# A change to a kernel

A Trainium2 kernel in raw Bass. Each change is traced through the code before it is run; then its result is given, and at the end why.

## The inputs

From the reference program:

~~~python
kernel_name = 'mk_gnn_resnorm_d4_gnn_r64_f7ae83'
~~~

The reference program's inputs, by name, type and shape:

~~~text
x: float32 [100000, 128]
src: int32 [50000]
dst: int32 [50000]
edge_attr_3: float32 [50000, 3]
edge_weight: float32 [50000]
L0_gnn_W: float32 [128, 128]
L0_gnn_att: float32 [1, 4, 64]
L0_gnn_bias: float32 [128]
L1_gnn_Wq: float32 [128, 128]
L1_gnn_Wk: float32 [128, 128]
L1_gnn_Wv: float32 [128, 128]
L1_gnn_Wo: float32 [128, 128]
L2_gnn_W0: float32 [128, 128]
L2_gnn_b0: float32 [128]
L2_gnn_W1: float32 [128, 128]
L2_gnn_b1: float32 [128]
L3_gnn_W_up0: float32 [32, 32]
L3_gnn_W_up1: float32 [32, 32]
L3_gnn_mlp_w0: float32 [8, 64]
L3_gnn_mlp_b0: float32 [64]
L3_gnn_mlp_w1: float32 [64, 64]
L3_gnn_mlp_b1: float32 [64]
L3_gnn_mlp_w2: float32 [64, 128]
L3_gnn_mlp_b2: float32 [128]
L3_gnn_W_out0: float32 [64, 32]
L3_gnn_W_out1: float32 [64, 32]
~~~

## The kernel

This version passes the check below. Parts that the changes do not touch are left out, as marked.

~~~python
from contextlib import ExitStack
import concourse.bass as bass
from concourse import mybir
ALU = mybir.AluOpType
ACT = mybir.ActivationFunctionType
F32 = mybir.dt.float32
I32 = mybir.dt.int32
P = 128
N = 100000
E = 50000
D = 128
HEADS = 4
HC = D // HEADS
CHUNKS = 392
EP = CHUNKS * P
SORTN = 65536
SORTF = SORTN // P
G = 8
SUPER = P * G
NSUPER = -(-N // SUPER)
LAST = N - SUPER
BUFS = 4
ITEMS = NSUPER
EIGHTS = CHUNKS // 8
PER_BUF = [-(-(ITEMS - u) // BUFS) for u in range(BUFS)]
# ... lines 26 to 36 left out
EPS = 1e-5
ROW1 = D + 4
# ... lines 39 to 43 left out
T12_Z = EP + N
# ... lines 45 to 53 left out
    def sb(name, shape, dtype=F32):
        return ctx.enter_context(nc.sbuf_tensor(f"{stage}_{name}", shape, dtype))
    def ps(name, shape, dtype=F32):
        return ctx.enter_context(nc.psum_tensor(f"{stage}_{name}", shape, dtype))
    def sem(name):
        owned.append(nc.alloc_semaphore(f"{stage}_{name}"))
        return owned[-1]
    def sems(name):
        return [sem(f"{name}{i}") for i in range(BUFS)]
# ... lines 63 to 67 left out
    count = [0]
    def link(instruction):
        count[0] += 1
        instruction.then_inc(sem, 1)
        engine.wait_ge(sem, count[0])
    return link
def loop_chain_of(engine, sem, t, per):
    count = [0]
    def link(instruction):
        count[0] += 1
        assert count[0] <= per
        instruction.then_inc(sem, 1)
        engine.wait_ge(sem, t * per + count[0])
    return link
def of_item(sems, t, u, back, by=1):
    return sems[(u - back) % BUFS], (t + (u - back) // BUFS) * by + by
def wait_item(engine, sems, t, u, back, by=1):
    if not isinstance(t, int) or BUFS * t + u - back >= 0:
        engine.wait_ge(*of_item(sems, t, u, back, by))
# ... lines 87 to 94 left out
        for f, lag, count in parts:
# ... lines 96 to 108 left out
def per_buf(count):
    return [-(-(count - u) // BUFS) for u in range(BUFS)]
# ... lines 111 to 113 left out
    base = N - P * width if is_item(t, u, count - 1) else t * (BUFS * P * width) + u * (P * width)
# ... lines 115 to 117 left out
def eight(tile, t, u):
    return tile[:, bass.ds(G * BUFS * t + G * u, G)]
def eight_each(tile, t, u):
    return tile[:, :, bass.ds(G * BUFS * t + G * u, G)]
def edge_rows(table, t, u, width=4):
    return table[bass.ds(t * (width * BUFS * P) + u * width * P, width * P), :].rearrange("(j p) d -> p j d", p=P)
def tile_rows(table, t, u, width=4):
    rows = table[bass.ds(t * (width * BUFS * P) + u * width * P, width * P), :]
    return rows.rearrange("(k p j) d -> p k (j d)", p=P, j=4)
def part_rows(table, t, u):
    rows = table[bass.ds(t * (4 * BUFS * P) + u * 4 * P, 4 * P), :]
    return rows.rearrange("(p j) d -> p j d", j=4)[:, :, 0:D]
def as_tile_rows(tile):
    return tile.rearrange("p (k j) d -> p k (j d)", j=4)
def goes_on(K, t, u, width=4):
# ... lines 133 to 138 left out
        sb, ps, sem, sems, owned = stage_makers(nc, ctx, "prep")
# ... lines 140 to 146 left out
        rows = CHUNKS // 4
# ... lines 148 to 328 left out
            dve.tensor_scalar(K["wvo"][:], pw2[:, 3, :], 0.5, None, ALU.mult)
# ... lines 330 to 366 left out
        sb, ps, sem, sems, owned = stage_makers(nc, ctx, "sort")
        xd = [sb(f"xd{u}", [P, 4, D]) for u in range(BUFS)]
        xs = [sb(f"xs{u}", [P, 4, D]) for u in range(BUFS)]
# ... lines 370 to 377 left out
        place = sb("place", [P, SORTF], I32)
# ... lines 379 to 384 left out
        diff = sb("diff", [P, SORTF // 2])
        tpd, tps = [ps(f"tpd{v}", [P, 4, P]) for v in range(2)], [ps(f"tps{v}", [P, 4, P]) for v in range(2)]
        sps = ps("sps", [P, 4, P])
        shift = ps("shift", [P, D])
# ... lines 389 to 399 left out
        run = sb("run", [1, 4 * P])
# ... lines 401 to 405 left out
        norm = norm_of(sb, sems, K["quarter_eps2"], x, [tile[:, :, 0:D] for tile in o] * 2, width=WIDE, bufs=2)
# ... lines 407 to 409 left out
        chain_v, padded, loaded, place_ready = sem("chain_v"), sem("padded"), sem("loaded"), sem("place_ready")
        place_known = sem("place_known")
        records_ready, records_turned, sorted_ready, stored = sem("records_ready"), sem("records_turned"), sem("sorted_ready"), sem("stored")
# ... lines 413 to 616 left out
                dve.tensor_tensor(o[u % 2][:, :, D], norm["sd"][u][:], rs1[u][:], ALU.mult).then_inc(ratio[u], 1)
# ... lines 618 to 659 left out
            def root(t, u):
                act.wait_ge(norm["stats_ready"][u], t + 1)
                wait_item(act, ratio, t, u, 4)
                act.activation(norm["sd"][u][:], norm["mv"][u][:, :, 1], ACT.Sqrt, bias=K["quarter_eps2"][:, 0:1],
                               scale=(1.0 + EPS / 4.0) / D).then_inc(norm["root_ready"][u], 1)
                act.activation(sd1[u][:], norm["mv"][u][:, :, 1], ACT.Sqrt, bias=K["eps"][:, 0:1], scale=1.0 / D).then_inc(second_root[u], 1)
# ... lines 666 to 709 left out
QUARTER = CHUNKS // 4
# ... lines 711 to 726 left out
def turn_by_tensor(pe, turner, ident, first=0, last=None):
# ... lines 728 to 758 left out
def segment_scan(dve, link, turner, seg, kind, out, v, done=0):
# ... lines 760 to 789 left out
        o, carried = out[:, h, :], seg["ccol"][:, h:h + 1]
# ... lines 791 to 798 left out
        sb, ps, sem, sems, owned = stage_makers(nc, ctx, "gsm")
# ... lines 800 to 806 left out
        run = sb("run", [P, HEADS, CHUNKS])
# ... lines 808 to 829 left out
        hp = [ps(f"hp{v}", [P, 4, D]) for v in range(2)]
# ... lines 831 to 834 left out
        norm = norm_of(sb, sems, K["eps2"], y, [tile[:, :, 0:D] for tile in o], width=4)
        loaded, idx_ready, gathered = sem("loaded"), sem("idx_ready"), sems("gathered")
# ... lines 837 to 917 left out
            def root(t, u):
                act.wait_ge(norm["stats_ready"][u], t + 1)
                wait_item(act, ratio, t, u, 4)
                act.activation(norm["sd"][u][:], norm["mv"][u][:, :, 1], ACT.Sqrt, bias=K["eps2"][:, 0:1],
                               scale=(1.0 + EPS) / D).then_inc(norm["root_ready"][u], 1)
                act.activation(sd1[u][:], norm["mv"][u][:, :, 1], ACT.Sqrt, bias=K["eps"][:, 0:1], scale=1.0 / D).then_inc(second_root[u], 1)
            def apply(t, u):
                wait_item(act, out_stored, t, u, 4, 16)
                norm_apply(norm, act, t, u, row_stored)
# ... lines 927 to 976 left out
            def scale(t, u):
                norm_scale(norm, dve, t, u)
                dve.wait_ge(second_root[u], t + 1)
                dve.reciprocal(rs1[u][:], sd1[u][:]).then_inc(inverted[u], 1)
                dve.wait_ge(inverted[u], t + 1)
                wait_item(dve, row_stored, t, u, 4, 16)
                dve.tensor_tensor(o[u][:, :, D], norm["sd"][u][:], rs1[u][:], ALU.mult).then_inc(ratio[u], 1)
# ... lines 984 to 1045 left out
        sb, ps, sem, sems, owned = stage_makers(nc, ctx, "gsu")
        raw = sb("raw", [P, CHUNKS, ROWA])
        v = sb("v", [P, HEADS + 2, CHUNKS])
        run = sb("run", [P, HEADS + 1, CHUNKS])
        quarter = CHUNKS // 4
        rows = sb("rows", [P, HEADS + 2, 4 * P])
        roots = sb("roots", [P, CHUNKS])
        fallback, known, place = sb("fallback", [P, CHUNKS]), sb("known", [P, CHUNKS]), sb("place", [P, CHUNKS])
        where, bits = sb("where", [P, CHUNKS], I32), sb("bits", [P, CHUNKS], I32)
        shift = sb("shift", [P, CHUNKS])
        turned = [ps(f"turned{i}", [P, 4, P]) for i in range(2)]
        turner = turner_of(sb, ps, sem)
        loaded, chain_v, raw_zero = sem("loaded"), sem("chain_v"), sem("raw_zero")
# ... lines 1059 to 1125 left out
            link(dve.tensor_tensor(K["dlastB"][:], K["dinvB"][:], K["lastB"][:], ALU.mult))
# ... lines 1127 to 1150 left out
def norm_of(sb, sems, eps, y, o, width=G, root_degree=None, bufs=BUFS, ps=None):
    norm = {"y": y, "o": o, "eps": eps, "root_degree": root_degree, "width": width, "bufs": bufs}
    for name, shape in [("stats", [P, width, 6]), ("diff", [P, width]), ("mv", [P, width, 2]), ("sd", [P, width]),
                        ("rs", [P, width]), ("nb", [P, width])]:
        norm[name] = [sb(f"{name}{u}", shape) for u in range(BUFS)]
    norm["sums"], norm["squares"] = [tile[:, :, 0] for tile in norm["mv"]], [tile[:, :, 1] for tile in norm["mv"]]
    norm["var"], norm["odd"], norm["gap"] = norm["squares"], None, norm["diff"]
    norm["links"] = 4
    if ps is not None:
        small = ps("small", [P, BUFS, 10 * width])
        norm["stats"] = [small[:, u, 0:6 * width].rearrange("p (g k) -> p g k", k=6) for u in range(BUFS)]
        norm["gap"], norm["sums"], norm["squares"] = [[small[:, u, k * width:(k + 1) * width] for u in range(BUFS)] for k in (6, 7, 8)]
        norm["odd"] = [sb(f"odd{u}", [P, width, 3]) for u in range(BUFS)]
        norm["links"] = 5
        norm["plain"] = [small[:, u, 9 * width:10 * width] for u in range(BUFS)]
    for name in ("stats_ready", "root_ready", "scale_ready", "normed", "chain", "weighted"):
        norm[name] = sems(f"norm_{name}")
    return norm
def norm_measure(norm, dve, t, u, added=None):
    for g in range(norm["width"]):
        bn = dve.bn_stats(norm["stats"][u][:, g, :], norm["y"][u][:, g, :])
    bn.then_inc(norm["chain"][u], 1)
    base = norm["links"] * t
    dve.wait_ge(norm["chain"][u], base + 1)
    even, odd, diff, gap = norm["stats"][u][:, :, 0:3], norm["stats"][u][:, :, 3:6], norm["diff"][u][:], norm["gap"][u][:]
    if norm["odd"] is not None:
        dve.tensor_copy(norm["odd"][u][:], odd).then_inc(norm["chain"][u], 1)
        dve.wait_ge(norm["chain"][u], base + 2)
        base, odd = base + 1, norm["odd"][u]
        dve.tensor_tensor(gap, even[:, :, 1], odd[:, :, 1], ALU.subtract)
    dve.tensor_tensor(diff, even[:, :, 1], odd[:, :, 1], ALU.subtract)
    dve.tensor_tensor(norm["sums"][u], even[:, :, 1], odd[:, :, 1], ALU.add)
    dve.tensor_tensor(norm["squares"][u], even[:, :, 2], odd[:, :, 2], ALU.add).then_inc(norm["chain"][u], 1)
    dve.wait_ge(norm["chain"][u], base + 2)
    dve.scalar_tensor_tensor(out=diff, in0=gap, scalar=D / 4.0, in1=diff, op0=ALU.mult, op1=ALU.mult).then_inc(norm["chain"][u], 1)
    dve.wait_ge(norm["chain"][u], base + 3)
    if added is None:
        dve.tensor_tensor(norm["var"][u], norm["squares"][u], diff, ALU.add).then_inc(norm["stats_ready"][u], 1)
    else:
        dve.tensor_tensor(norm["var"][u], norm["squares"][u], diff, ALU.add).then_inc(added[1], 1)
        dve.wait_ge(added[1], t + 1)
        dve.tensor_tensor(norm["var"][u], norm["var"][u], added[0], ALU.add).then_inc(norm["stats_ready"][u], 1)
def norm_root(norm, act, t, u, bias=None):
    act.wait_ge(norm["stats_ready"][u], t + 1)
    act.activation(norm["sd"][u][:], norm["var"][u], ACT.Sqrt, bias=(bias or norm["eps"])[:, 0:1], scale=1.0 / D).then_inc(norm["root_ready"][u], 1)
def norm_scale(norm, dve, t, u, reused=True, factor=None):
    dve.wait_ge(norm["root_ready"][u], t + 1)
    if reused:
        wait_item(dve, norm["normed"], t, u, 4)
    if norm["root_degree"] is not None:
        dve.tensor_tensor(norm["sd"][u][:], norm["sd"][u][:], norm["root_degree"](t, u), ALU.mult).then_inc(norm["weighted"][u], 1)
        dve.wait_ge(norm["weighted"][u], t + 1)
    if factor is None:
        dve.reciprocal(norm["rs"][u][:], norm["sd"][u][:]).then_inc(norm["chain"][u], 1)
    else:
        dve.reciprocal(norm["plain"][u], norm["sd"][u][:]).then_inc(norm["weighted"][u], 1)
        dve.wait_ge(norm["weighted"][u], t + 1)
        dve.tensor_tensor(norm["rs"][u][:], norm["plain"][u], factor, ALU.mult).then_inc(norm["chain"][u], 1)
    dve.wait_ge(norm["chain"][u], norm["links"] * (t + 1))
    dve.scalar_tensor_tensor(out=norm["nb"][u][:], in0=norm["sums"][u], scalar=-0.5, in1=norm["rs"][u][:],
                             op0=ALU.mult, op1=ALU.mult).then_inc(norm["scale_ready"][u], 1)
def norm_apply(norm, act, t, u, stored, by=16):
    act.wait_ge(norm["scale_ready"][u], t + 1)
    wait_item(act, stored, t, u, norm["bufs"], by)
    for g in range(norm["width"]):
        ac = act.activation(norm["o"][u][:, g, :], norm["y"][u][:, g, :], ACT.Identity,
                            bias=norm["nb"][u][:, g:g + 1], scale=norm["rs"][u][:, g:g + 1])
    ac.then_inc(norm["normed"][u], 1)
def first_layer(nc, A, T, K):
    with ExitStack() as ctx:
        sb, ps, sem, sems, owned = stage_makers(nc, ctx, "l0")
# ... lines 1222 to 1226 left out
        hp = [ps(f"hp{v}", [P, G, D]) for v in range(2)]
        loaded, turned, copied, multiplied = sems("loaded"), sems("turned"), sems("copied"), sems("multiplied")
        shifted, scaled, summed, stored, o_set = sems("shifted"), sems("scaled"), sems("summed"), sems("stored"), sem("o_set")
        norm = norm_of(sb, sems, K["eps"], y, [tile[:, :, 0:D] for tile in o], width=G, ps=ps)
        block = ctx.enter_context(nc.Block())
        @block.sync
        def _(sp):
            def load(t, u):
                wait_item(sp, summed, t, u, 4)
                sp.dma_start(as_tile_rows(x[u][:]), tile_rows(T["xdst"], t, u, G)).then_inc(loaded[u], 16)
            def store(t, u):
                sp.wait_ge(norm["normed"][u], t + 1)
                sp.dma_start(tile_rows(T["t12"][0:EP], t, u, G), as_tile_rows(o[u][:])).then_inc(stored[u], 16)
            pipeline(sp, (load, 0, EIGHTS), (store, 6, EIGHTS))
            for u in range(BUFS):
                sp.wait_ge(stored[u], 16 * per_buf(EIGHTS)[u])
        @block.gpsimd
        def _(pool):
            def shift(t, u):
                pool.wait_ge(turned[u], t + 1)
                pool.tensor_tensor(x[u][:], x[u][:], K["bias0"][:].unsqueeze(1).broadcast_to([P, G, D]), ALU.add).then_inc(shifted[u], 1)
# ... lines 1248 to 1253 left out
        def _(pe):
            def turn(t, u):
                pe.wait_ge(loaded[u], 16 * t + 16)
# ... lines 1257 to 1260 left out
            def multiply(t, u):
                pe.wait_ge(copied[u], t + 1)
                wait_item(pe, scaled, t, u, 2)
                for j in range(G):
                    mm = pe.matmul(hp[u % 2][:, j, :], xT[u % 2][:, j, :], K["wh"][:], start=True, stop=True)
                mm.then_inc(multiplied[u], 1)
            pipeline(pe, (multiply, 1, EIGHTS), (turn, 0, EIGHTS))
        @block.scalar
        def _(act):
            def copy(t, u):
                act.wait_ge(turned[u], t + 1)
                wait_item(act, multiplied, t, u, 2)
                act.copy(xT[u % 2][:], tp[:]).then_inc(copied[u], 1)
            act.wait_ge(o_set, BUFS)
            pipeline(act, (copy, 0, EIGHTS), (lambda t, u: norm_root(norm, act, t, u), 4, EIGHTS), (lambda t, u: norm_apply(norm, act, t, u, stored), 5, EIGHTS))
        @block.vector
        def _(dve):
            def scale(t, u):
                dve.wait_ge(multiplied[u], t + 1)
                wait_item(dve, norm["normed"], t, u, 4)
                dve.tensor_tensor(y[u][:].rearrange("p j (a c) -> p j a c", a=HEADS),
                                  hp[u % 2][:].rearrange("p j (a c) -> p j a c", a=HEADS),
                                  eight_each(K["totB"], t, u)[:, 0:HEADS].rearrange("p a j -> p j a").unsqueeze(3).broadcast_to([P, G, HEADS, HC]),
                                  ALU.mult).then_inc(scaled[u], 1)
            def measure(t, u):
                dve.wait_ge(summed[u], t + 1)
                norm_measure(norm, dve, t, u)
            for u in range(BUFS):
                dve.memset(o[u][:, :, D:ROW1], 1.0).then_inc(o_set, 1)
            pipeline(dve, (measure, 4, EIGHTS), (scale, 2, EIGHTS), (lambda t, u: norm_scale(norm, dve, t, u), 4, EIGHTS))
    end_stage(nc, owned)
# ... lines 1292 to 1302 stand in the diff
            if s >= lag and (s - lag) % every == 0 and (s - lag) // every < count:
                f((s - lag) // every)
# ... lines 1305 to 1329 stand in the diff
        carried = sb("carried", [ROWS, 4])
        fade = [sb(f"fade{v}", [P, 1]) for v in range(2)]
        start = sb("start", [P, 1])
# ... lines 1333 to 1348 stand in the diff
        def _(pool):
            for q in range(ITEMS):
                if q >= RING:
# ... lines 1352 to 1358 stand in the diff
            def load(q):
                if q >= BUFS:
                    sp.wait_ge(turned, q - BUFS + 1)
                sp.dma_start(xd[q % BUFS][:], part_rows(T["t12"][0:EP], q // BUFS, q % BUFS)).then_inc(loaded[q % BUFS], 16)
            def load_flags(b):
                if b >= 2:
                    sp.wait_ge(soft_v, V_STEPS * (b - 1))
                for side in range(2):
                    line = T["cont"][0:1, b * ROWS * P + side:(b + 1) * ROWS * P + side]
                    sp.dma_start(flags[b % 2][:, side, :], line.rearrange("a (c p) -> (a c) p", p=P)).then_inc(flags_loaded[b % 2], 16)
            def load_goes(q):
# ... lines 1370 to 1387 stand in the diff
                pe.wait_ge(loaded[q % BUFS], 16 * (q // BUFS) + 16)
                if q >= 1:
                    pe.wait_ge(copied, q)
                for j in range(4):
                    tr = pe.transpose(tp[:, j, :], xd[q % BUFS][:, j, :], K["ident"][:])
                tr.then_inc(turned, 1)
            def multiply(q):
                pe.wait_ge(copied, q + 1)
                if q >= 2:
                    pe.wait_ge(dotted, q - 1)
                for j in range(4):
                    mm = pe.matmul(qp[q % 2][:, j, :], xdT[q % 2][:, j, :], K["wqk"][:], start=True, stop=True)
                mm.then_inc(multiplied, 1)
            def turn_weighted(q):
                pe.wait_ge(weighted, q + 1)
                if q >= 2:
                    pe.wait_ge(scanned, q - 1)
                for j in range(4):
                    tr = pe.transpose(wtp[q % 2][:, j, :], xw[q % 2][:, j, :], K["ident"][:])
# ... lines 1407 to 1423 stand in the diff
                pe.transpose(small[0:ROWS, 0:P], block_scores[b % 2][:], K["ident"][:]).then_inc(soft_p, 1)
            def turn_tops(b):
                pe.wait_ge(soft_v, V_STEPS * b + 2)
                column_to_row(small[0:1, 0:ROWS], ahead[:, P - 1:P])
                column_to_row(small[0:1, ROWS:2 * ROWS], back[:, 0:1]).then_inc(soft_p, 1)
            def turn_carried_tops(b):
                pe.wait_ge(soft_v, V_STEPS * b + 3)
                row_to_column(small[0:ROWS, 0:1], top_ahead[0:1, 0:ROWS])
                row_to_column(small[0:ROWS, 1:2], top_back[0:1, 1:ROWS + 1]).then_inc(soft_p, 1)
            def turn_sums(b):
                pe.wait_ge(soft_v, V_STEPS * b + 5)
                pe.matmul(small[:, 2 * P:2 * P + 1], ones[:], e[0:1, P:P + 1], start=True, stop=True)
                column_to_row(small[0:1, 0:ROWS], run[:, P - 1:P]).then_inc(soft_p, 1)
            def turn_carried_sums(b):
                pe.wait_ge(soft_v, V_STEPS * b + 6)
                row_to_column(small[0:ROWS, 0:1], sums[0:1, 0:ROWS]).then_inc(soft_p, 1)
# ... lines 1440 to 1452 stand in the diff
                act.wait_ge(turned, q + 1)
                if q >= 2:
                    act.wait_ge(multiplied, q - 1)
                act.copy(xdT[q % 2][:], tp[:]).then_inc(copied, 1)
            def weight(q):
                act.wait_ge(soft_v, V_STEPS * (q // BLOCK + 1))
                if q >= 2:
# ... lines 1460 to 1497 stand in the diff
                dve.tensor_scalar(cuts[:], now[:], -1.0, BIG, ALU.add, ALU.mult)
                dve.tensor_tensor_scan(joined[:, 0, :], now[:, 0, :], zeros[:], 1.0, ALU.mult, ALU.add)
                link(dve.tensor_tensor_scan(joined[:, 1, ::-1], now[:, 1, ::-1], zeros[:], 1.0, ALU.mult, ALU.add))
                dve.tensor_scalar(unjoined[:], joined[:], -1.0, BIG, ALU.add, ALU.mult).then_inc(soft_v, 1)
            def scan_tops(b):
                dve.wait_ge(soft_p, P_STEPS * b + 1)
                dve.wait_ge(soft_v, V_STEPS * b + 1)
                link(dve.tensor_copy(row_joined[:].rearrange("a k c -> a (k c)"), small[0:1, P:P + 2 * ROWS]))
                link(dve.tensor_scalar(row_unjoined[:], row_joined[:], -1.0, BIG, ALU.add, ALU.mult))
                link(dve.tensor_copy(scores[:], small[0:ROWS, 0:P]))
                dve.tensor_tensor_scan(ahead[:], cuts[:, 0, :], scores[:], -BIG, ALU.add, ALU.max)
                dve.tensor_tensor_scan(back[:, ::-1], cuts[:, 1, ::-1], scores[:, ::-1], -BIG, ALU.add, ALU.max).then_inc(soft_v, 1)
            def scan_row_tops(b):
                dve.wait_ge(soft_p, P_STEPS * b + 2)
                if b:
                    link(dve.tensor_copy(top_ahead[:, 0:1], top_ahead[:, ROWS:ROWS + 1]))
                dve.tensor_tensor_scan(top_ahead[:, 1:ROWS + 1], row_unjoined[:, 0, :], small[0:1, 0:ROWS], top_ahead[:, 0:1], ALU.add, ALU.max)
                dve.tensor_tensor_scan(top_back[:, ROWS - 1::-1], row_unjoined[:, 1, ::-1], small[0:1, 2 * ROWS - 1:ROWS - 1:-1], -BIG,
                                       ALU.add, ALU.max).then_inc(soft_v, 1)
            def shift(b):
                dve.wait_ge(soft_p, P_STEPS * b + 3)
                dve.wait_ge(soft_v, V_STEPS * b + 3)
                link(dve.tensor_copy(carried[:, 0:2], small[0:ROWS, 0:2]))
                dve.scalar_tensor_tensor(out=ahead[:], in0=unjoined[:, 0, :], scalar=carried[:, 0:1], in1=ahead[:], op0=ALU.add, op1=ALU.max)
                link(dve.scalar_tensor_tensor(out=back[:], in0=unjoined[:, 1, :], scalar=carried[:, 1:2], in1=back[:], op0=ALU.add, op1=ALU.max))
                link(dve.tensor_tensor(top[:], ahead[:], back[:], ALU.max))
                dve.tensor_tensor(shifted[:, 0:P], scores[:], top[:], ALU.subtract)
                dve.tensor_scalar(shifted[0:1, P:P + 1], top_ahead[:, 0:1], top[0:1, 0:1], 0.0, ALU.subtract, ALU.min).then_inc(soft_v, 1)
            def scan_sums(b):
                dve.wait_ge(exped, b + 1)
                dve.tensor_tensor_scan(run[:], flags[b % 2][:, 0, :], e[:, 0:P], 0.0, ALU.mult, ALU.add).then_inc(soft_v, 1)
            def scan_row_sums(b):
                dve.wait_ge(soft_p, P_STEPS * b + 4)
                dve.tensor_copy(fade[b % 2][:], small[:, 2 * P:2 * P + 1])
# ... lines 1532 to 1547 stand in the diff
                if q >= BUFS:
                    dve.wait_ge(att_made, q - BUFS + 1)
                if q >= 1:
                    dve.wait_ge(scanned, q)
                first = sc[(q - 1) % BUFS][:, 4 * P - 1:4 * P]
                if q and q % BLOCK == 0:
                    link(dve.tensor_tensor(start[:], first, fade[q // BLOCK % 2][:], ALU.mult))
                    first = start[:]
# ... lines 1556 to 1579 stand in the diff
            dve.memset(top_ahead[:], -BIG)
            dve.memset(top_back[:], -BIG)
# ... lines 1582 to 1592 stand in the diff
        sb, ps, sem, sems, owned = stage_makers(nc, ctx, "gs0")
        xs = [sb(f"xs{u}", [P, 4, ROW1]) for u in range(BUFS)]
        own = [sb(f"own{u}", [P, 4, D]) for u in range(BUFS)]
        sc = [sb(f"sc{u}", [P, 4 * P]) for u in range(BUFS)]
        line = [sb(f"line{u}", [P, 4 * P]) for u in range(BUFS)]
        y = [sb(f"y{u}", [P, 4 * P]) for u in range(BUFS)]
        zT = [sb(f"zT{u}", [P, 4 * P]) for u in range(BUFS)]
        o = [sb(f"o{u}", [P, 4, D]) for u in range(BUFS)]
# ... lines 1601 to 1603 left out
        hp = [ps(f"hp{v}", [P, 4, D]) for v in range(2)]
        gathered, own_loaded = sems("gathered"), sems("own_loaded")
        turned, scanned, lifted, taken = sems("turned"), sems("scanned"), sems("lifted"), sems("taken")
        line_loaded, z_ready, multiplied = sems("line_loaded"), sems("z_ready"), sems("multiplied")
        ready, stored, zero_set = sems("ready"), sems("stored"), sem("zero_set")
        goes_loaded, cont_loaded = sems("goes_loaded"), sem("cont_loaded")
# ... lines 1610 to 1620 left out
        def _(sp):
            def load(t, u):
                wait_item(sp, scanned, t, u, 4)
                wait_item(sp, turned, t, u, 4)
                sp.dma_start(own[u][:], part_rows(T["t12"][T12_Z:T12_Z + EP], t, u)).then_inc(own_loaded[u], 16)
            def load_goes(t, u):
                wait_item(sp, scanned, t, u, 4)
                line_of = T["cont"][0:1, bass.ds(t * (4 * BUFS * P) + u * 4 * P, 4 * P)]
                sp.dma_start(goes[u][:], line_of.broadcast_to([P, 4 * P])).then_inc(goes_loaded[u], 16)
# ... lines 1630 to 1633 left out
            def store(t, u):
                sp.wait_ge(ready[u], t + 1)
                sp.dma_start(tile_rows(T["z1"][0:EP], t, u), as_tile_rows(o[u][:])).then_inc(stored[u], 16)
            pipeline(sp, (load, 0), (load_goes, 0), (load_line, 1), (store, 9))
            for u in range(BUFS):
                sp.wait_ge(stored[u], 16 * PER_BUF[u])
            sp.wait_ge(cont_loaded, 64)
        @block.tensor
        def _(pe):
            def turn(t, u):
                pe.wait_ge(gathered[u], 64 * t + 64)
                pe.wait_ge(own_loaded[u], 16 * t + 16)
# ... lines 1646 to 1649 left out
            def lift(t, u):
                pe.wait_ge(scanned[u], t + 1)
                wait_item(pe, taken, t, u, 2)
                pe.matmul(zp[u % 2][:], K["w0"][:], sc[u][:], start=True, stop=True).then_inc(lifted[u], 1)
            def multiply(t, u):
                pe.wait_ge(z_ready[u], t + 1)
                wait_item(pe, ready, t, u, 2)
                for j in range(4):
                    mm = pe.matmul(hp[u % 2][:, j, :], zT[u][:, j * P:(j + 1) * P], K["w1"][:], start=True, stop=True)
                mm.then_inc(multiplied[u], 1)
            pipeline(pe, (multiply, 5), (lift, 2), (turn, 0))
        @block.scalar
        def _(act):
# ... lines 1663 to 1666 left out
            def scale(t, u):
                act.wait_ge(multiplied[u], t + 1)
                wait_item(act, stored, t, u, 4, 16)
                for j in range(4):
                    ac = act.activation(o[u][:, j, :], hp[u % 2][:, j, :], ACT.Copy, scale=K["dlast2B"][:, bass.ds(4 * BUFS * t + 4 * u + j, 1)])
                ac.then_inc(ready[u], 1)
# ... lines 1673 to 1677 left out
        def _(dve):
            def scan(t, u):
# ... lines 1680 to 1696 left out
def gcn_second(nc, A, T, K):
    with ExitStack() as ctx:
        sb, ps, sem, sems, owned = stage_makers(nc, ctx, "gs1")
        xs = [sb(f"xs{u}", [P, 4, D]) for u in range(BUFS)]
        own = [sb(f"own{u}", [P, 4, D]) for u in range(BUFS)]
        x2 = [sb(f"x2{u}", [P, 4, D]) for u in range(BUFS)]
        r = [sb(f"r{u}", [P, 4, D]) for u in range(BUFS)]
        root = [sb(f"root{u}", [4, P]) for u in range(BUFS)]
        blocks = sb("blocks", [4, 4, D])
        sc = [sb(f"sc{u}", [P, 4 * P]) for u in range(BUFS)]
# ... lines 1707 to 1709 left out
        hp = [ps(f"hp{v}", [P, 4, D]) for v in range(2)]
        gathered, own_loaded, x_loaded, root_loaded = sems("gathered"), sems("own_loaded"), sems("x_loaded"), sems("root_loaded")
        lifted = sems("lifted")
        turned, scanned, multiplied, summed = sems("turned"), sems("scanned"), sems("multiplied"), sems("summed")
        stored, zero_set, o_set, blocks_zero, blocks_set, degree_added = sems("stored"), sem("zero_set"), sem("o_set"), sem("blocks_zero"), sem("blocks_set"), sems("degree_added")
        norm = norm_of(sb, sems, K["eps"], y, [tile[:, :, 0:D] for tile in o], width=4)
# ... lines 1716 to 1726 left out
        def _(sp):
# ... lines 1728 to 1730 left out
            def load_own(t, u):
                wait_item(sp, turned, t, u, 4)
                sp.dma_start(as_tile_rows(own[u][:]), tile_rows(T["z1"][0:EP], t, u)).then_inc(own_loaded[u], 16)
# ... lines 1734 to 1739 left out
            def store(t, u):
                sp.wait_ge(norm["normed"][u], t + 1)
                sp.dma_start(tile_rows(T["x3"][0:EP], t, u), as_tile_rows(o[u][:])).then_inc(stored[u], 16)
# ... lines 1743 to 1746 left out
        def _(pe):
            def turn(t, u):
# ... lines 1749 to 1754 left out
            def multiply(t, u):
# ... lines 1756 to 1759 left out
                for j in range(4):
                    mm = pe.matmul(hp[u % 2][:, j, :], lhsT=sc[u][:, j * P:(j + 1) * P], rhs=K["ident"][:], start=False, stop=(j == 3), is_transpose=True)
# ... lines 1762 to 1800 left out
        sb, ps, sem, sems, owned = stage_makers(nc, ctx, "mss")
        xs = [sb(f"xs{u}", [P, 4, ROW1]) for u in range(BUFS)]
# ... lines 1803 to 1805 left out
        sc = [sb(f"sc{u}", [P, 4 * P]) for u in range(BUFS)]
# ... lines 1807 to 1815 left out
        hp, wp = ps("hp", [P, 4, P]), ps("wp", [P, 4, D])
# ... lines 1817 to 1825 left out
        reduced, combined, scattered, zero_set = sems("reduced"), sems("combined"), sems("scattered"), sem("zero_set")
        norm = norm_of(sb, sems, K["eps"], y, o, width=4)
# ... lines 1828 to 1975 left out
    T = {}
# ... lines 1977 to 1992 left out
    K = {}
# ... lines 1994 to 2002 left out
        K[n] = sb(n, [P, 1])
    for n in ("dstB", "lastB", "ids", "dinvB", "dinv2B", "dsqrtB", "dlastB", "dlast2B", "degepsB"):
        K[n] = sb(n, [P, CHUNKS])
    K["rhatB"] = sb("rhatB", [P, 3, CHUNKS])
    for n in ("src_idx", "dst_idx", "scat_idx", "idx_a", "idx_b"):
        K[n] = sb(n, [P, CHUNKS], I32)
# ... lines 2009 to 2011 left out
    T = tables(nc, shown)
# ... lines 2013 to 2015 left out
        sb = stage_makers(nc, ctx, "kept")[0]
        K = kept(sb)
# ... lines 2018 to 2049 left out
~~~

## The check

Each version is built for the chip and then run in the instruction-level simulator with its race detector on. The run must end, and the outputs must be finite and agree with the reference within bounds. A version can fail by a data race, a semaphore race, a deadlock, NaN or inf, wrong values, a read of memory that it has not written, or a refusal by the build. The simulator fills memory that was never written with NaN and refuses most reads of bytes that still belong to an earlier tile.

## Change 1, to the kernel above

~~~diff
--- before.py
+++ after.py
@@ -1292,11 +1292,14 @@
 BLOCK = 7
 BLOCKS = ITEMS // BLOCK
 ROWS = 4 * BLOCK
-RING = 20
-PAIRS = ITEMS // 2
+RING = 3 * BLOCK
+QUAD = 4
+QUADS = -(-ITEMS // QUAD)
 FIRST_STEP = BLOCK + 1
 WEIGHT_LAG = FIRST_STEP + 8
-assert BLOCKS * BLOCK == ITEMS and PAIRS * 2 == ITEMS
+MEASURE_LAG = WEIGHT_LAG + 3 + QUAD
+APPLY_LAG = MEASURE_LAG + 2
+assert BLOCKS * BLOCK == ITEMS
 def in_slots(*parts):
     for s in range(max(lag + every * (count - 1) for _, lag, every, count in parts) + 1):
         for f, lag, every, count in parts:
@@ -1305,25 +1308,28 @@
 def attention(nc, A, T, K):
     with ExitStack() as ctx:
         sb, ps, sem, sems, owned = stage_makers(nc, ctx, "att")
-        xs = [sb(f"xs{r}", [P, 4, ROW1]) for r in range(RING)]
+        xs = sb("xs", [P, RING, 4, ROW1])
         xd = [sb(f"xd{u}", [P, 4, D]) for u in range(BUFS)]
         xdT = [sb(f"xdT{v}", [P, 4, P]) for v in range(2)]
         prod = [sb(f"prod{v}", [P, 4, D]) for v in range(2)]
-        four_scores = [sb(f"fs{u}", [P, 4]) for u in range(BUFS)]
+        block_dots = [sb(f"bd{v}", [P, ROWS]) for v in range(2)]
         block_scores = [sb(f"bs{v}", [P, ROWS]) for v in range(2)]
         xw = [sb(f"xw{v}", [P, 4, D]) for v in range(2)]
         sc = [sb(f"sc{u}", [P, 4 * P]) for u in range(BUFS)]
         goes = [sb(f"goes{u}", [P, 4 * P], mybir.dt.uint8) for u in range(BUFS)]
-        own = [sb(f"own{u}", [P, G, ROW1]) for u in range(BUFS)]
-        y = [sb(f"y{u}", [P, G, D]) for u in range(BUFS)]
-        o = [sb(f"o{v}", [P, G, ROW1]) for v in range(2)]
-        kB, wB, rdB = sb("kB", [P, CHUNKS]), sb("wB", [P, CHUNKS]), sb("rdB", [P, CHUNKS])
+        own = [sb(f"own{u}", [P, 4, ROW1]) for u in range(BUFS)]
+        y = [sb(f"y{v}", [P, 4 * QUAD, D]) for v in range(2)]
+        o = [sb(f"o{u}", [P, 4, ROW1]) for u in range(BUFS)]
+        stats = [sb(f"stats{v}", [P, 4 * QUAD, 6]) for v in range(2)]
+        diff, sums_of, var = [[sb(f"{name}{v}", [P, 4 * QUAD]) for v in range(2)] for name in ("diff", "total", "var")]
+        sd, rs, nb = [[sb(f"{name}{v}", [P, 4 * QUAD]) for v in range(2)] for name in ("sd", "rs", "nb")]
+        wB, rdB = sb("wB", [P, CHUNKS]), sb("rdB", [P, CHUNKS])
         flags = [sb(f"flags{v}", [ROWS, 2, P], mybir.dt.uint8) for v in range(2)]
         zeros, ones = sb("zeros", [ROWS, P]), sb("ones", [1, P])
         cuts, joined, unjoined = sb("cuts", [ROWS, 2, P]), sb("joined", [ROWS, 2, P]), sb("unjoined", [ROWS, 2, P])
         scores, ahead, back, top = sb("scores", [ROWS, P]), sb("ahead", [ROWS, P]), sb("back", [ROWS, P]), sb("top", [ROWS, P])
         shifted, e = sb("shifted", [ROWS, P + 1]), sb("e", [ROWS, P + 1])
-        run, rden = sb("run", [ROWS, P]), sb("rden", [ROWS, P])
+        run = sb("run", [ROWS, P])
         row_joined, row_unjoined = sb("row_joined", [1, 2, ROWS]), sb("row_unjoined", [1, 2, ROWS])
         top_ahead, top_back, sums = sb("top_ahead", [1, ROWS + 1]), sb("top_back", [1, ROWS + 1]), sb("sums", [1, ROWS + 1])
         last_sum = sb("last_sum", [1, 1])
@@ -1333,16 +1339,16 @@
         tp = ps("tp", [P, 4, P])
         qp = [ps(f"qp{v}", [P, 4, D]) for v in range(2)]
         wtp = [ps(f"wtp{v}", [P, 4, P]) for v in range(2)]
-        hp = ps("hp", [P, 4, D])
+        hp = [ps(f"hp{v}", [P, 4, D]) for v in range(2)]
         small = ps("soft", [P, 4 * P])
-        loaded, own_loaded, goes_loaded, stored, applied = sems("loaded"), sems("own_loaded"), sems("goes_loaded"), sems("stored"), sems("applied")
+        loaded, own_loaded, goes_loaded, stored = sems("loaded"), sems("own_loaded"), sems("goes_loaded"), sems("stored")
         gathered = [sem(f"gathered{r}") for r in range(RING)]
         flags_loaded = [sem(f"flags_loaded{v}") for v in range(2)]
         turned, copied, multiplied, dotted, kept = sem("turned"), sem("copied"), sem("multiplied"), sem("dotted"), sem("kept")
         soft_v, soft_p, exped = sem("soft_v"), sem("soft_p"), sem("exped")
         weighted, weight_turned, scanned, att_made, combined = sem("weighted"), sem("weight_turned"), sem("scanned"), sem("att_made"), sem("combined")
         chain_v, o_set = sem("chain_v"), sem("o_set")
-        norm = norm_of(sb, sems, K["quarter_eps"], y, [tile[:, :, 0:D] for tile in o] * 2, width=G, bufs=2, ps=ps)
+        counted, measured, rooted, scale_made, applied = sem("counted"), sem("measured"), sem("rooted"), sem("scale_made"), sem("applied")
         block = ctx.enter_context(nc.Block())
         V_STEPS, P_STEPS = 8, 6
         @block.gpsimd
@@ -1352,7 +1358,7 @@
                     pool.wait_ge(weighted, q - RING + 1)
                 for j in range(4):
                     c = 4 * q + j
-                    pool.indirect_dma_start(xs[q % RING][:, j, :], None, T["t12"][0:EP + N],
+                    pool.indirect_dma_start(xs[:, q % RING, j, :], None, T["t12"][0:EP + N],
                                             bass.IndirectOffsetOnAxis(K["idx_a"][:, c:c + 1], 0)).then_inc(gathered[q % RING], 16)
         @block.sync
         def _(sp):
@@ -1370,18 +1376,18 @@
                 if q >= BUFS:
                     sp.wait_ge(scanned, q - BUFS + 1)
                 sp.dma_start(goes[q % BUFS][:], T["cont"][0:1, q * 4 * P:(q + 1) * 4 * P].broadcast_to([P, 4 * P])).then_inc(goes_loaded[q % BUFS], 16)
-            def load_own(p):
-                if p >= BUFS:
-                    sp.wait_ge(combined, 2 * (p - BUFS) + 2)
-                sp.dma_start(as_tile_rows(own[p % BUFS][:]), tile_rows(T["t12"][0:EP], p // BUFS, p % BUFS, G)).then_inc(own_loaded[p % BUFS], 16)
-            def store(p):
-                t, u = p // BUFS, p % BUFS
-                sp.wait_ge(applied[u], t + 1)
-                sp.dma_start(tile_rows(T["t12"][T12_Z:T12_Z + EP], t, u, G), as_tile_rows(o[u % 2][:])).then_inc(stored[u], 16)
+            def load_own(q):
+                if q >= BUFS:
+                    sp.wait_ge(combined, q - BUFS + 1)
+                sp.dma_start(as_tile_rows(own[q % BUFS][:]), tile_rows(T["t12"][0:EP], q // BUFS, q % BUFS)).then_inc(own_loaded[q % BUFS], 16)
+            def store(q):
+                t, u = q // BUFS, q % BUFS
+                sp.wait_ge(applied, q + 1)
+                sp.dma_start(tile_rows(T["t12"][T12_Z:T12_Z + EP], t, u), as_tile_rows(o[u][:])).then_inc(stored[u], 16)
             in_slots((load, 0, 1, ITEMS), (load_flags, 3, BLOCK, BLOCKS), (load_goes, WEIGHT_LAG - 2, 1, ITEMS),
-                     (load_own, WEIGHT_LAG - 2, 2, PAIRS), (store, WEIGHT_LAG + 7, 2, PAIRS))
+                     (load_own, WEIGHT_LAG - 1, 1, ITEMS), (store, APPLY_LAG + 1, 1, ITEMS))
             for u in range(BUFS):
-                sp.wait_ge(stored[u], 16 * per_buf(PAIRS)[u])
+                sp.wait_ge(stored[u], 16 * PER_BUF[u])
         @block.tensor
         def _(pe):
             def turn(q):
@@ -1407,17 +1413,17 @@
                 tr.then_inc(weight_turned, 1)
             def attend(q):
                 pe.wait_ge(scanned, q + 1)
-                if q >= 1:
-                    pe.wait_ge(combined, q)
-                for j in range(4):
-                    mm = pe.matmul(hp[:, j, :], sc[q % BUFS][:, j * P:(j + 1) * P], K["wvo"][:], start=True, stop=True)
+                if q >= 2:
+                    pe.wait_ge(combined, q - 1)
+                for j in range(4):
+                    mm = pe.matmul(hp[q % 2][:, j, :], sc[q % BUFS][:, j * P:(j + 1) * P], K["wvo"][:], start=True, stop=True)
                 mm.then_inc(att_made, 1)
             def column_to_row(out, column):
                 return pe.transpose(out, column, K["ident"][0:ROWS, 0:ROWS])
             def row_to_column(out, row):
                 return pe.transpose(out, row, K["ident"][0:1, 0:1])
             def turn_scores(b):
-                pe.wait_ge(kept, BLOCK * (b + 1))
+                pe.wait_ge(kept, b + 1)
                 pe.wait_ge(soft_v, V_STEPS * b + 1)
                 column_to_row(small[0:1, P:P + ROWS], joined[:, 0, P - 1:P])
                 column_to_row(small[0:1, P + ROWS:P + 2 * ROWS], joined[:, 1, 0:1])
@@ -1440,13 +1446,12 @@
             def turn_weights(b):
                 pe.wait_ge(soft_v, V_STEPS * b + 7)
                 column_to_row(small[:, 0:ROWS], e[:, 0:P])
-                column_to_row(small[:, ROWS:2 * ROWS], rden[:]).then_inc(soft_p, 1)
-            pe.wait_ge(o_set, 3)
-            in_slots((turn_weights, FIRST_STEP + 7, BLOCK, BLOCKS), (turn_scores, FIRST_STEP + 1, BLOCK, BLOCKS),
-                     (turn_tops, FIRST_STEP + 2, BLOCK, BLOCKS), (turn_carried_tops, FIRST_STEP + 3, BLOCK, BLOCKS),
-                     (turn_sums, FIRST_STEP + 5, BLOCK, BLOCKS), (turn_carried_sums, FIRST_STEP + 6, BLOCK, BLOCKS),
-                     (attend, WEIGHT_LAG + 2, 1, ITEMS), (multiply, 1, 1, ITEMS), (turn, 0, 1, ITEMS),
-                     (turn_weighted, WEIGHT_LAG, 1, ITEMS))
+                column_to_row(small[:, ROWS:2 * ROWS], run[:]).then_inc(soft_p, 1)
+            pe.wait_ge(o_set, BUFS + 1)
+            in_slots((turn_scores, FIRST_STEP + 1, BLOCK, BLOCKS), (turn_tops, FIRST_STEP + 2, BLOCK, BLOCKS),
+                     (turn_carried_tops, FIRST_STEP + 3, BLOCK, BLOCKS), (turn_sums, FIRST_STEP + 5, BLOCK, BLOCKS),
+                     (turn_carried_sums, FIRST_STEP + 6, BLOCK, BLOCKS), (turn_weights, FIRST_STEP + 7, BLOCK, BLOCKS),
+                     (attend, WEIGHT_LAG + 2, 1, ITEMS), (multiply, 1, 1, ITEMS), (turn, 0, 1, ITEMS), (turn_weighted, WEIGHT_LAG, 1, ITEMS))
         @block.scalar
         def _(act):
             def copy(q):
@@ -1460,38 +1465,43 @@
                     act.wait_ge(weight_turned, q - 1)
                 for j in range(4):
                     c = 4 * q + j
-                    ac = act.activation(xw[q % 2][:, j, :], xs[q % RING][:, j, 0:D], ACT.Copy, scale=wB[:, c:c + 1])
+                    ac = act.activation(xw[q % 2][:, j, :], xs[:, q % RING, j, 0:D], ACT.Copy, scale=wB[:, c:c + 1])
                 ac.then_inc(weighted, 1)
             def exponents(b):
                 act.wait_ge(soft_v, V_STEPS * b + 4)
                 act.activation(e[:], shifted[:], ACT.Exp).then_inc(exped, 1)
-            def root(p):
-                norm_root(norm, act, p // BUFS, p % BUFS)
-            def apply(p):
-                t, u = p // BUFS, p % BUFS
-                act.wait_ge(norm["scale_ready"][u], t + 1)
-                wait_item(act, stored, t, u, 2, 16)
-                for j in range(G):
-                    ac = act.activation(o[u % 2][:, j, 0:D], y[u][:, j, :], ACT.Identity, bias=norm["nb"][u][:, j:j + 1], scale=norm["rs"][u][:, j:j + 1])
-                ac.then_inc(applied[u], 1)
-            act.wait_ge(o_set, 3)
-            in_slots((exponents, FIRST_STEP + 4, BLOCK, BLOCKS), (weight, WEIGHT_LAG, 1, ITEMS), (copy, 0, 1, ITEMS),
-                     (root, WEIGHT_LAG + 4, 2, PAIRS), (apply, WEIGHT_LAG + 5, 2, PAIRS))
+            def root(k):
+                act.wait_ge(measured, k + 1)
+                act.activation(sd[k % 2][:], var[k % 2][:], ACT.Sqrt, bias=K["quarter_eps"][:, 0:1], scale=1.0 / D).then_inc(rooted, 1)
+            def apply(q):
+                k, base, u = q // QUAD, 4 * (q % QUAD), q % BUFS
+                act.wait_ge(scale_made, k + 1)
+                wait_item(act, stored, q // BUFS, u, 4, 16)
+                for j in range(4):
+                    g = base + j
+                    ac = act.activation(o[u][:, j, 0:D], y[k % 2][:, g, :], ACT.Identity, bias=nb[k % 2][:, g:g + 1], scale=rs[k % 2][:, g:g + 1])
+                ac.then_inc(applied, 1)
+            act.wait_ge(o_set, BUFS + 1)
+            in_slots((weight, WEIGHT_LAG, 1, ITEMS), (copy, 0, 1, ITEMS), (root, MEASURE_LAG, QUAD, QUADS),
+                     (apply, APPLY_LAG, 1, ITEMS), (exponents, FIRST_STEP + 3, BLOCK, BLOCKS))
         @block.vector
         def _(dve):
             link = chain_of(dve, chain_v)
+            def ring_factors(b):
+                first = BLOCK * b % RING
+                return xs[:, first:first + BLOCK, :, D]
             def dot(q):
                 dve.wait_ge(multiplied, q + 1)
                 dve.wait_ge(gathered[q % RING], 64 * (q // RING) + 64)
-                rows = xs[q % RING]
-                for j in range(4):
-                    dt = dve.tensor_tensor_reduce(prod[q % 2][:, j, :], qp[q % 2][:, j, :], rows[:, j, 0:D], 1.0, 0.0, ALU.mult, ALU.add,
-                                                  four_scores[q % BUFS][:, j:j + 1])
+                for j in range(4):
+                    place = 4 * (q % BLOCK) + j
+                    dt = dve.tensor_tensor_reduce(prod[q % 2][:, j, :], qp[q % 2][:, j, :], xs[:, q % RING, j, 0:D], 1.0, 0.0, ALU.mult, ALU.add,
+                                                  block_dots[q // BLOCK % 2][:, place:place + 1])
                 dt.then_inc(dotted, 1)
-                dve.wait_ge(dotted, q + 1)
-                dve.tensor_copy(kB[:, 4 * q:4 * q + 4], rows[:, :, D])
-                place = 4 * (q % BLOCK)
-                dve.tensor_tensor(block_scores[q // BLOCK % 2][:, place:place + 4], four_scores[q % BUFS][:], rows[:, :, D], ALU.mult).then_inc(kept, 1)
+            def scale_dots(b):
+                dve.wait_ge(dotted, BLOCK * (b + 1))
+                dve.tensor_tensor(block_scores[b % 2][:].rearrange("p (q j) -> p q j", j=4), block_dots[b % 2][:].rearrange("p (q j) -> p q j", j=4),
+                                  ring_factors(b), ALU.mult).then_inc(kept, 1)
             def find_flags(b):
                 dve.wait_ge(flags_loaded[b % 2], 32 * (b // 2) + 32)
                 now = flags[b % 2]
@@ -1532,16 +1542,16 @@
                 link(dve.tensor_tensor(sums[:, 0:1], last_sum[:], e[0:1, P:P + 1], ALU.mult))
                 link(dve.tensor_tensor_scan(sums[:, 1:ROWS + 1], row_joined[:, 0, :], small[0:1, 0:ROWS], sums[:, 0:1], ALU.mult, ALU.add))
                 dve.tensor_copy(last_sum[:], sums[:, ROWS:ROWS + 1]).then_inc(soft_v, 1)
-            def invert_sums(b):
+            def finish_sums(b):
                 dve.wait_ge(soft_p, P_STEPS * b + 5)
                 link(dve.tensor_copy(carried[:, 2:3], small[0:ROWS, 0:1]))
-                link(dve.scalar_tensor_tensor(out=run[:], in0=joined[:, 0, :], scalar=carried[:, 2:3], in1=run[:], op0=ALU.mult, op1=ALU.add))
-                dve.reciprocal(rden[:], run[:]).then_inc(soft_v, 1)
+                dve.scalar_tensor_tensor(out=run[:], in0=joined[:, 0, :], scalar=carried[:, 2:3], in1=run[:], op0=ALU.mult, op1=ALU.add).then_inc(soft_v, 1)
             def take_weights(b):
                 dve.wait_ge(soft_p, P_STEPS * b + 6)
                 cols = slice(b * ROWS, (b + 1) * ROWS)
-                dve.tensor_copy(rdB[:, cols], small[:, ROWS:2 * ROWS])
-                dve.tensor_tensor(wB[:, cols], small[:, 0:ROWS], kB[:, cols], ALU.mult).then_inc(soft_v, 1)
+                dve.reciprocal(rdB[:, cols], small[:, ROWS:2 * ROWS])
+                dve.tensor_tensor(wB[:, cols].rearrange("p (q j) -> p q j", j=4), small[:, 0:ROWS].rearrange("p (q j) -> p q j", j=4),
+                                  ring_factors(b), ALU.mult).then_inc(soft_v, 1)
             def scan(q):
                 dve.wait_ge(weight_turned, q + 1)
                 dve.wait_ge(goes_loaded[q % BUFS], 16 * (q // BUFS) + 16)
@@ -1556,24 +1566,44 @@
                 dve.tensor_tensor_scan(sc[q % BUFS][:], goes[q % BUFS][:], wtp[q % 2][:].rearrange("p j i -> p (j i)"), first,
                                        ALU.mult, ALU.add).then_inc(scanned, 1)
             def combine(q):
-                p, half = q // 2, q % 2
+                k, base = q // QUAD, 4 * (q % QUAD)
                 dve.wait_ge(att_made, q + 1)
-                dve.wait_ge(own_loaded[p % BUFS], 16 * (p // BUFS) + 16)
-                wait_item(dve, applied, p // BUFS, p % BUFS, 4)
-                for j in range(4):
-                    g, c = 4 * half + j, 4 * q + j
-                    st = dve.scalar_tensor_tensor(out=y[p % BUFS][:, g, :], in0=hp[:, j, :], scalar=rdB[:, c:c + 1], in1=own[p % BUFS][:, g, 0:D],
+                dve.wait_ge(own_loaded[q % BUFS], 16 * (q // BUFS) + 16)
+                if q >= 2 * QUAD:
+                    dve.wait_ge(applied, q - 2 * QUAD + 1)
+                for j in range(4):
+                    c = 4 * q + j
+                    st = dve.scalar_tensor_tensor(out=y[k % 2][:, base + j, :], in0=hp[q % 2][:, j, :], scalar=rdB[:, c:c + 1], in1=own[q % BUFS][:, j, 0:D],
                                                   op0=ALU.mult, op1=ALU.add)
                 st.then_inc(combined, 1)
-            def measure(p):
-                dve.wait_ge(combined, 2 * p + 2)
-                norm_measure(norm, dve, p // BUFS, p % BUFS)
-            def scale(p):
-                t, u = p // BUFS, p % BUFS
-                wait_item(dve, applied, t, u, 4)
-                norm_scale(norm, dve, t, u, reused=False, factor=eight(K["dlastB"], t, u))
+            def count(q):
+                k, base = q // QUAD, 4 * (q % QUAD)
+                dve.wait_ge(combined, q + 1)
+                for g in range(base, base + 4):
+                    bn = dve.bn_stats(stats[k % 2][:, g, :], y[k % 2][:, g, :])
+                bn.then_inc(counted, 1)
+            def measure(k):
+                v, wide = k % 2, slice(0, 4 * min(QUAD, ITEMS - QUAD * k))
+                dve.wait_ge(counted, min(QUAD * (k + 1), ITEMS))
+                if k >= 2:
+                    dve.wait_ge(applied, QUAD * (k - 1))
+                even, odd = stats[v][:, wide, 0:3], stats[v][:, wide, 3:6]
+                dve.tensor_tensor(diff[v][:, wide], even[:, :, 1], odd[:, :, 1], ALU.subtract)
+                dve.tensor_tensor(sums_of[v][:, wide], even[:, :, 1], odd[:, :, 1], ALU.add)
+                link(dve.tensor_tensor(var[v][:, wide], even[:, :, 2], odd[:, :, 2], ALU.add))
+                link(dve.scalar_tensor_tensor(out=diff[v][:, wide], in0=diff[v][:, wide], scalar=D / 4.0, in1=diff[v][:, wide], op0=ALU.mult, op1=ALU.mult))
+                dve.tensor_tensor(var[v][:, wide], var[v][:, wide], diff[v][:, wide], ALU.add).then_inc(measured, 1)
+            def scale(k):
+                v, size = k % 2, 4 * min(QUAD, ITEMS - QUAD * k)
+                dve.wait_ge(rooted, k + 1)
+                link(dve.reciprocal(sd[v][:, 0:size], sd[v][:, 0:size]))
+                link(dve.tensor_tensor(rs[v][:, 0:size], sd[v][:, 0:size], K["dlastB"][:, 4 * QUAD * k:4 * QUAD * k + size], ALU.mult))
+                dve.scalar_tensor_tensor(out=nb[v][:, 0:size], in0=sums_of[v][:, 0:size], scalar=-0.5, in1=rs[v][:, 0:size],
+                                         op0=ALU.mult, op1=ALU.mult).then_inc(scale_made, 1)
+            for u in range(BUFS):
+                dve.memset(o[u][:, :, D:ROW1], 0.0).then_inc(o_set, 1)
             for v in range(2):
-                dve.memset(o[v][:, :, D:ROW1], 0.0).then_inc(o_set, 1)
+                dve.memset(var[v][:], 1.0)
             dve.memset(zeros[:], 0.0)
             dve.memset(ones[:], 1.0)
             dve.memset(shifted[:], 0.0)
@@ -1582,11 +1612,13 @@
             dve.memset(last_sum[:], 0.0)
             link(dve.memset(sc[BUFS - 1][:], 0.0))
             dve.sem_inc(o_set, 1)
-            in_slots((take_weights, FIRST_STEP + 7, BLOCK, BLOCKS), (dot, 2, 1, ITEMS), (scan, WEIGHT_LAG + 1, 1, ITEMS), (combine, WEIGHT_LAG + 2, 1, ITEMS),
-                     (measure, WEIGHT_LAG + 3, 2, PAIRS), (scale, WEIGHT_LAG + 4, 2, PAIRS),
-                     (find_flags, FIRST_STEP, BLOCK, BLOCKS), (scan_tops, FIRST_STEP + 1, BLOCK, BLOCKS), (scan_row_tops, FIRST_STEP + 2, BLOCK, BLOCKS),
-                     (shift, FIRST_STEP + 3, BLOCK, BLOCKS), (scan_sums, FIRST_STEP + 4, BLOCK, BLOCKS),
-                     (scan_row_sums, FIRST_STEP + 5, BLOCK, BLOCKS), (invert_sums, FIRST_STEP + 6, BLOCK, BLOCKS))
+            in_slots((dot, 2, 1, ITEMS), (scale_dots, FIRST_STEP, BLOCK, BLOCKS), (find_flags, FIRST_STEP, BLOCK, BLOCKS),
+                     (scan_row_tops, FIRST_STEP + 2, BLOCK, BLOCKS), (shift, FIRST_STEP + 3, BLOCK, BLOCKS),
+                     (scan_sums, FIRST_STEP + 4, BLOCK, BLOCKS), (scan_row_sums, FIRST_STEP + 5, BLOCK, BLOCKS),
+                     (finish_sums, FIRST_STEP + 6, BLOCK, BLOCKS), (take_weights, FIRST_STEP + 7, BLOCK, BLOCKS),
+                     (scan_tops, FIRST_STEP + 1, BLOCK, BLOCKS),
+                     (scan, WEIGHT_LAG + 1, 1, ITEMS), (combine, WEIGHT_LAG + 2, 1, ITEMS), (count, WEIGHT_LAG + 3, 1, ITEMS),
+                     (measure, MEASURE_LAG, QUAD, QUADS), (scale, MEASURE_LAG + 1, QUAD, QUADS))
     end_stage(nc, owned)
 def gcn_first(nc, A, T, K):
     with ExitStack() as ctx:
~~~

### Trace

1. The diff, in order.
 - Constants: ITEMS = 98, so RING = 21, QUADS = 25, FIRST_STEP = 8, WEIGHT_LAG = 16, MEASURE_LAG = 23, APPLY_LAG = 25, BLOCKS = 14, ROWS = 28.
 - Buffers: `xs` becomes one tensor; `block_dots`, `stats`, `diff`, `sums_of`, `var`, `sd`, `rs`, `nb` are new; `own`, `y`, `o` change shape; `kB`, `rden`, `four_scores` go.
 - PSUM and semaphores: `hp` becomes two tensors and the norm's PSUM tensor goes; `counted`, `measured`, `rooted`, `scale_made` and a single `applied` replace the norm's.
 - Pool: gathers into `xs[:, q % RING, j, :]`.
 - SP: `load_own` and `store` run per item.
 - PE: `attend` uses `hp[q % 2]`, `kept` counts blocks, `run` is transposed in place of `rden`, `o_set` becomes 5, and the slot list is reordered.
 - ACT: new `root` and `apply`; `exponents` moves to slot 11 + 7b, last in its slot.
 - DVE: `scale_dots`, `count`, `measure` and `scale` are new or rewritten; `finish_sums` and `take_weights` change; `in_slots` is reordered, with `take_weights` moved from first to after `find_flags`.

2. Space. `xs` goes from 20·2112 = 42240 to 21·2112 = 44352 bytes per partition, while `own` falls from 16896 to 8448, and `y` (16384) and `o` (8448) keep their totals. The small new tensors do not outweigh that. PSUM: tp 1, qp 2, wtp 2, hp 2, small 1, which is 8 banks of 2 KiB. It fits exactly.

3. Ring. Could slot q % 21 be refilled while still wanted? Pool waits `weighted >= q - RING + 1`. Item 21 needs weight(0), at ACT slot 16, while dot(21) is at DVE slot 23, so no cycle appears. `ring_factors(b)` starts at 0, 7 or 14 and never wraps. `take_weights(b)` reads the ring's column D, so the refill is safe only if weight(7b) really follows take_weights(b). That is taken up in step 6.

4. Quad pipeline. count(q) is at slot 19 + q and measure(k) at 23 + 4k; k = 0 needs counted 4, reached at slot 22. k = 24 needs 98, reached at slot 116, before 119. scale(0) is at 24 and apply(0) at 25.
 Reuse of `y`: combine(8) at slot 26 waits `applied >= 1`, and apply(0) is at slot 25. Middle case, combine(50): it waits `applied >= 43`, so apply(42), the reader of the same base 8 in y[0], is done.
 Reuse of `var`, `sd`, `rs`, `nb`: measure(2) waits `applied >= 4`, which covers all readers in quad 0, since apply follows `scale_made`, which follows `rooted`. The last quad has 8 columns; root reads all 16 of var[0], and the rest hold quad 22's values. `wait_item(act, stored, ..., 4, 16)` guards `o`. Every overwrite here is gated.

5. `o_set`. Four memsets of `o` plus `dve.sem_inc(o_set, 1)` give 5, equal to BUFS + 1, which PE and ACT wait for. `hp[q % 2]`: attend(q) waits `combined >= q - 1`, so combine(q-2) has left that tensor. The score path: scale_dots(b) waits `dotted >= 7(b+1)`, dot(7b+6) being at the same slot 8 + 7b and listed earlier; turn_scores waits `kept >= b + 1`.

6. `soft_v` counting. Each block makes 8 increments on the DVE: find_flags 1, scan_tops 2, scan_row_tops 3, shift 4, scan_sums 5, scan_row_sums 6, finish_sums 7, take_weights 8. The waits use absolute counts 8b + n. Does the DVE still issue the eight of block b before the first of block b+1?
 take_weights(b) is in slot 15 + 7b. find_flags(b+1) is in slot 8 + 7(b+1) = 15 + 7b, the same slot. `in_slots` calls parts of one slot in list order. The old list put `take_weights` first. The new one has `dot, scale_dots, find_flags, ..., take_weights`. So find_flags(b+1) now comes first.

7. Trip by hand, b = 0. Slot 14: finish_sums(0) brings `soft_v` to 7. Slot 15: dot(13), scale_dots(1), then find_flags(1), whose last instruction `dve.tensor_scalar(unjoined...).then_inc(soft_v, 1)` brings `soft_v` to 8. Only then does take_weights(0) wait on `soft_p` 6, compute rdB and write `wB[:, 0:28]`, bringing it to 9.
 ACT's weight(0) runs `act.wait_ge(soft_v, V_STEPS * (q // BLOCK + 1))`, that is 8, and reads `scale=wB[:, c:c + 1]`. The wait is met by find_flags(1), before wB's columns are written.

8. Is there another order from take_weights(0) to weight(0)? ACT's earlier work in slot 15 is copy(15), which waits `turned` 16. PE issues turn(15) after turn_weights(0), which waits `soft_v` 7 only; that orders ACT after the transpose, not after the DVE multiply. exponents(0) waits for 4. The conditional wait in weight is on `weight_turned`, from PE. find_flags(1) waits only for `flags_loaded[1]`, loaded from slot 10. No edge closes it. The Trainium skill's architecture page says engines run in parallel and synchronise only through semaphores, so the DVE write and the ACT read of wB are unordered.

9. Middle trip, b = 6: weight(42) waits 56, and find_flags(7) supplies 56 while take_weights(6) supplies 57. Last block, b = 13: no find_flags(14) exists, so weight(91) waits 112 and take_weights(13) supplies it. Thirteen of fourteen blocks are exposed. A side effect is that weight(0) can let Pool refill ring slot 0 while take_weights(0) still reads its column D.

10. Could this hang or be a semaphore race? scan_tops(1) waits `soft_v` 9, issued earlier on the DVE by take_weights(0); turn_scores(1) on PE waits 9 and gets it. No cycle arises. All increments of `soft_v` come from the DVE in a fixed order, so the increment meeting 8 is definite, though it is the wrong one.

11. Forecast. The quad pipeline, ring and space close. The fault is the unordered access to `wB` between take_weights on the DVE and weight on ACT, present on every schedule from block 0. If ACT gets there first, it reads columns never written, so an unwritten read or NaN could be the label instead; on a slower ACT only the race remains. A data race reported by the detector is the most likely first failure.

Verdict before the run: it fails with a data race (chance of passing: 4 in 100).

### Result

The version failed with a data race.

~~~text
RaceCondition: Single-core race (core 0)
READ(att_wB) without proper synchronization with prior op WRITE(att_wB) which is DVE instruction #6319, but this READ is only synchronized with DVE instructions through #6317.
Prior Instruction I-19764 : DVE TensorTensor out=[dt.float32@att_wB_set:[[392, 128], [1, 28]]] in=[dt.float32@att_soft_set:[[512, 128], [1, 28]], dt.float32@att_xs_set+128:[[11088, 128], [132, 28]]] op=AluOpType.mult  update:S[att_soft_v]++1
Current Instruction I-18117 : ACT Activation wait:S[att_soft_v]>=8 out=[dt.float32@att_xw0_set:[[512, 128], [1, 128]]] in=[dt.float32@att_xs_set:[[11088, 128], [1, 128]], 0, dt.float32@att_wB_set:[[392, 128], [1, 1]], 0] func=ActivationFunctionType.Copy 
~~~

## Trying a fix

Step 7 found it: weight(0)'s `att_soft_v >= 8` is met at DVE #6317, the last instruction of find_flags(1), while take_weights(0) writes `att_wB` at #6319. A repair can make take_weights(b) the eighth increment; restoring its order before find_flags does so without changing any count.

~~~diff
--- before.py
+++ after.py
@@ -1613,8 +1613,9 @@
             link(dve.memset(sc[BUFS - 1][:], 0.0))
             dve.sem_inc(o_set, 1)
-            in_slots((dot, 2, 1, ITEMS), (scale_dots, FIRST_STEP, BLOCK, BLOCKS), (find_flags, FIRST_STEP, BLOCK, BLOCKS),
+            in_slots((dot, 2, 1, ITEMS), (scale_dots, FIRST_STEP, BLOCK, BLOCKS),
+                     (take_weights, FIRST_STEP + 7, BLOCK, BLOCKS), (find_flags, FIRST_STEP, BLOCK, BLOCKS),
                      (scan_row_tops, FIRST_STEP + 2, BLOCK, BLOCKS), (shift, FIRST_STEP + 3, BLOCK, BLOCKS),
                      (scan_sums, FIRST_STEP + 4, BLOCK, BLOCKS), (scan_row_sums, FIRST_STEP + 5, BLOCK, BLOCKS),
-                     (finish_sums, FIRST_STEP + 6, BLOCK, BLOCKS), (take_weights, FIRST_STEP + 7, BLOCK, BLOCKS),
+                     (finish_sums, FIRST_STEP + 6, BLOCK, BLOCKS),
                      (scan_tops, FIRST_STEP + 1, BLOCK, BLOCKS),
                      (scan, WEIGHT_LAG + 1, 1, ITEMS), (combine, WEIGHT_LAG + 2, 1, ITEMS), (count, WEIGHT_LAG + 3, 1, ITEMS),
~~~

In slot 15 + 7b, take_weights(b) now issues before find_flags(b+1), so count 8(b+1) means `wB` is written and ring column D is read. It waits for turn_weights(b), which needs only finish_sums(b) from the previous DVE slot, so no cycle appears. Space and counts are unchanged. The remaining risk is a second fault in the quad norm or ring that the early race hid; their printed waits close. Chance of passing: 88 in 100.

The patched version passed the check.

The pass confirms that `take_weights(b)` issued before `find_flags(b+1)` closes the race in the simulator; the patched version was not run on a chip. It is a cure, and the counts and every other part of the change stay. It gives up one overlap: `find_flags(b+1)` now stands behind the `soft_p` wait of `take_weights(b)`. The printed code shows no second place to mend. Making `take_weights(b)` the eighth increment is one repair and not the only one: a semaphore of its own, raised by `take_weights(b)` and awaited by `weight`, would order the two as well.

## Why change 1 failed

When all increments of a semaphore come from one engine in a fixed order, as those of `soft_v` do from the DVE, a wait on an absolute count orders the waiter after whichever increment brings the counter to that count. `in_slots` calls the parts of one slot in list order, so the list decides which of the two parts in slot 15 + 7b gives the eighth increment of the block. Before the change, `take_weights` stood first in the list.

A chip would be exposed too: engines synchronise only through semaphores, per the Trainium skill's architecture page, so ACT could scale with unwritten `wB` columns (not run).

The trace in hindsight. Steps 6 to 8 decided it: the slot shared by both parts, the list order, and a wait met by the wrong increment. The message confirms the racing pair and the wait value; that `find_flags(1)` supplies that value follows from the code.

Recounted: 98 / 7 = 14 blocks, 25 quads, `xs` 21·2112 = 44352 bytes, 13 of 14 blocks exposed, `soft_v` 56 and 57 at b = 6.

Step 9's side effect, an early refill of the ring slot while `take_weights` still reads column D, comes from the same order; the patched version no longer has it, since `weight` now follows `take_weights`. Its pass also settles, for the simulator, the doubt left before the fix about the quad norm and the ring.

To carry over. When instructions that increment one semaphore waited on by absolute count are reordered, recount which instruction delivers each awaited value, especially in a slot schedule where the next block's first step shares a slot with this block's last.
